# A change to a kernel

A Trainium2 kernel in raw Bass. Each change is traced through the code before it is run; then its result is given, and at the end why.

## The inputs

The reference program's inputs, by name, type and shape:

~~~text
x: float32 [6250, 256]
src: int32 [100000]
dst: int32 [100000]
L0_gnn_W_self: float32 [256, 256]
L0_gnn_W_neigh: float32 [256, 256]
L0_gnn_b: float32 [256]
L0_ffn_gamma: float32 [256]
L0_ffn_beta: float32 [256]
L0_ffn_Wr: float32 [256, 8]
L0_ffn_br: float32 [8]
L0_ffn_W1: float32 [8, 256, 512]
L0_ffn_b1: float32 [8, 512]
L0_ffn_W2: float32 [8, 512, 256]
L0_ffn_b2: float32 [8, 256]
~~~

## The kernel

This version passes the check below. Parts that the changes do not touch are left out, as marked.

~~~python
import math
from contextlib import ExitStack
import concourse.bass as bass
from concourse import mybir
P = 128
F32 = mybir.dt.float32
I32 = mybir.dt.int32
U32 = mybir.dt.uint32
ALU = mybir.AluOpType
ACT = mybir.ActivationFunctionType
AX = mybir.AxisListType
# ... lines 12 to 17 stand in the diff
XF = 3
XP = 6
XR = 9
XW = 3
# ... lines 22 to 25 left out
RAW = 6
DENSE_BLOCKS = (0, 3, 6, 9, 18, 27, 47)
# ... lines 28 to 39 left out
BLOCK_STEPS = {"turn": (0, 0), "copy": (1, 0), "product": (2, 1), "x1": (3, 1), "root": (3, 1), "normal": (4, 2),
               "store": (4, 2), "second": (5, 2), "turn_normal": (5, 3), "copy_normal": (6, 3), "router": (7, 4),
               "choose": (8, 4), "shares": (8, 4), "place": (9, 5), "slots": (10, 5), "count": (11, 6), "list": (12, 6),
               "scatter": (13, 7)}
TILE_STEPS = {"turn": (0, 0), "copy": (1, 0), "hidden": (2, 1), "bias": (3, 1), "gelu": (3, 1), "result": (4, 2),
              "weigh": (5, 2), "store": (7, 4), "add": (9, 5)}
DENSE_STEPS = {"hidden": (0, 0), "bias": (1, 0), "gelu": (1, 0), "result": (2, 1), "sum": (3, 1)}
def plan(NB, NG, NE):
    done_at = []
    for n in range(NB - 1):
        g = int((NG * GT * P * math.sqrt((NB - 1 - n) / NB) - 1024) // (GT * P))
# ... lines 51 to 89 left out
    dense_at = {step: [] for step in DENSE_STEPS}
# ... lines 91 to 101 left out
    tile_at["add"] = [max(tile_at["add"][:j + 1]) for j in range(len(tight))]
# ... lines 103 to 106 left out
        at = max(at, tile_at["add"][tiles - 1] + 4)
# ... lines 108 to 112 left out
def build(nc, x, src, dst, w_self, w_neigh, b_gnn, gamma, beta, w_r, b_r, w1, b1, w2, b2, out):
    NP, D = x.shape
    NB = NP // P
    NT = src.shape[1]
    NG = NT // GT
    DK = D // P
    NE, _, H = w1.shape
# ... lines 120 to 128 left out
    done_at, block_at, dense_at, lists, tile_at, list_of, order, merges = plan(NB, NG, NE)
    NJ = len(list_of)
    EARLY = NE * len(DENSE_BLOCKS)
# ... lines 132 to 137 left out
    rank = [n - sum(d < n for d in DENSE_BLOCKS) for n in range(NB)]
    for d, n in enumerate(DENSE_BLOCKS):
        assert n + 2 >= NB or dense_at["sum"][NE * d] < block_at["choose"][n + 2]
        assert d < 1 or dense_at["hidden"][NE * d - 1] <= block_at["copy_normal"][n]
    for step, of_tile in (("hidden", "hidden"), ("bias", "bias"), ("gelu", "gelu"), ("result", "result"), ("sum", "weigh")):
        slots_of = [tile_at[of_tile][i] if is_tile else dense_at[step][i] for is_tile, i in order]
# ... lines 144 to 146 left out
    END = max(tile_at["add"][-1] + 1, DENSE + NE + 1)
# ... lines 148 to 153 left out
    with ExitStack() as ctx:
        def sb(name, shape, dt=F32):
            return ctx.enter_context(nc.sbuf_tensor(name, shape, dt))
        def sem(name):
            return ctx.enter_context(nc.semaphore(name))
        bank = [ctx.enter_context(nc.psum_tensor(f"bank{i}", [P, 512], F32)) for i in range(8)]
        turned_b, hidden_b, result_b, sums_b, product_b, small_b = bank[2:8]
# ... lines 161 to 165 left out
        behind += XW * DK * H
        hid = [heap[:, behind + s * H:behind + (s + 1) * H].rearrange("p (k t) -> p k t", k=HK) for s in range(2)]
        assert behind + 2 * H <= NB * D
        agg = sb("agg", [P, NB + 1, D + 1])
# ... lines 170 to 175 stand in the diff
        bg_sb = sb("bg_sb", [P, D])
        wr_sb = sb("wr_sb", [P, DK, NE])
        br_sb = sb("br_sb", [P, NE])
        gb_sb = sb("gb_sb", [P, 2, DK])
# ... lines 180 to 183 left out
        ones = sb("ones", [P, P])
        iota = sb("iota", [P, P])
        iota_p = sb("iota_p", [P, 1])
        slots_of = sb("slots_of", [P, NB, 2], I32)
        slot_1 = sb("slot_1", [P, 2], I32)
        slot_2 = sb("slot_2", [P, 2], I32)
# ... lines 190 to 196 left out
        src_sb = sb("src_sb", [P, NT], I32)
        dst_i = sb("dst_i", [P, NT], I32)
        inside = sb("inside", [P, NT])
        target = sb("target", [P, NT])
        idx = sb("idx", [P, 1], I32)
# ... lines 202 to 209 stand in the diff
        claim = sb("claim", [1, NB - 1])
        stats = sb("stats", [P, NB, 6])
        mv = sb("mv", [P, NB, 2])
        rstd = sb("rstd", [P, NB])
# ... lines 214 to 235 left out
        cnt_i = sb("cnt_i", [1, NE], I32)
        full_i = sb("full_i", [1, NE], I32)
# ... lines 238 to 246 left out
        list_i = sb("list_i", [1, NJ_ALL, 2], I32)
        end_i = sb("end_i", [1, NE], I32)
        spread = [sb(f"spread{c}", [P, NE]) for c in range(2)]
        two_shares = sb("two_shares", [P, 2])
        dense_t = dst_i[:, 0:DK * P].bitcast(F32).rearrange("p (k t) -> p k t", k=DK)
        assert 2 * D + DK * P <= NT
        pair = [sb(f"pair{k}", [P, 2 * D]) for k in range(STAGE_BUFFERS - 1)]
        ring_flat = ring[:, :, :].rearrange("p a b -> p (a b)")
        merge_b = [dst_i[:, DK * P:DK * P + 2 * D].bitcast(F32), *(m[:, :] for m in pair)]
        merge_b += [ring_flat[:, k * 2 * D:(k + 1) * 2 * D] for k in range(GS * GT * (D + 1) // (2 * D))]
        merge_b += [onehot_flat[:, k * 2 * D:(k + 1) * 2 * D] for k in range(MERGE_BUFFERS - len(merge_b))]
# ... lines 258 to 263 left out
        in_scratch = NT // D
        y_out = [inside[:, s * D:(s + 1) * D] for s in range(in_scratch)] + [sb(f"y_out{s}", [P, D]) for s in range(in_scratch, XY)]
        small_in, dst_in, src_in, w2_in = (sem(n) for n in ("small_in", "dst_in", "src_in", "w2_in"))
        x_in = [sem(f"x_in{c}") for c in range(LC_N)]
        consts, agg_zero, ring_ones = (sem(n) for n in ("consts", "agg_zero", "ring_ones"))
# ... lines 269 to 279 stand in the diff
        class Pass:
            def __init__(self, name, planned):
                self.planned = planned
                def one(n):
# ... lines 284 to 290 stand in the diff
                self.x1_set = one("x1_set")
                self.moments = one("moments")
                self.root = one("root")
                self.normal = one("normal")
                self.second = one("second")
                self.normal_turned = one("normal_turned")
                self.normal_copied = one("normal_copied")
                self.routed = one("routed")
                self.lead_set = one("lead_set")
                self.shared = one("shared")
                self.chosen = one("chosen")
                self.placed = one("placed")
                self.acc_set = one("acc_set")
                self.rows_set = one("rows_set")
                self.counted = one("counted")
                self.listed = one("listed")
                self.ends_out = one("ends_out")
                self.row_turned = one("row_turned")
                self.row_copied = one("row_copied")
                self.hidden = one("hidden")
                self.biased = one("biased")
                self.gelu = one("gelu")
                self.result = one("result")
                self.y_set = one("y_set")
                self.y_put = ring_of("y_put", 2)
                self.c_degree = one("c_degree")
                self.c_sum = one("c_sum")
                self.c_scale = one("c_scale")
                self.c_choose = one("c_choose")
                self.c_place = one("c_place")
                self.c_list = one("c_list")
                self.c_y = one("c_y")
# ... lines 323 to 337 left out
        d_hidden, d_biased, d_gelu, d_result, d_sum, d_share, d_out = (
            sem(n) for n in ("d_hidden", "d_biased", "d_gelu", "d_result", "d_sum", "d_share", "d_out"))
        halved, merged = sem("halved"), sem("merged")
        taken = [sem(f"taken{k}") for k in range(MERGE_SEMS)]
        assert len(x_in) >= STAGE_BUFFERS and len(merges) - STAGE_MERGES <= MERGE_BUFFERS + STAGE_BUFFERS
        LAST = NB - 1
        block = ctx.enter_context(nc.Block())
        def group_row(t, i):
            if GS <= t < RAW:
                return rows[2 * (t - GS) + i // 2][:, i % 2, :]
            return ring[:, (t if t < GS else t - RAW + GS) % GS * GT + i, :]
# ... lines 349 to 376 left out
        def _(sp):
# ... lines 378 to 383 left out
            sp.dma_start(dst_i[:, :], dst).then_inc(dst_in, 16)
# ... lines 385 to 395 left out
            sp.dma_start(bg_sb[:, :], b_gnn.broadcast_to([P, D])).then_inc(small_in, 16)
            sp.dma_start(wr_sb[:, :, :], w_r.rearrange("(k p) n -> p k n", p=P)).then_inc(small_in, 16)
            sp.dma_start(br_sb[:, :], b_r.broadcast_to([P, NE])).then_inc(small_in, 16)
# ... lines 399 to 429 left out
            def store_dense(d):
                sp.wait_ge(d_sum, 2 * NE * (d + 1))
                sp.dma_start(nodes(out, NB - 1 - DENSE_BLOCKS[d]), x1_of(main, DENSE_BLOCKS[d])).then_inc(d_out, 16)
# ... lines 433 to 454 left out
            for t in range(END):
                if t in range(1, 2 * HK, 2):
                    k = t // 2
                    sp.wait_ge(summed, t)
                    sp.dma_start(w2_sb[:, k, :, :], w2[:, k * P:(k + 1) * P, :].rearrange("e p d -> p e d")).then_inc(w2_in, 16)
                if t == 2 * HK + 1:
                    sp.wait_ge(summed, t)
                    sp.dma_start(b1_sb[:, :, :], b1).then_inc(w2_in, 16)
                    sp.dma_start(b2_sb[:, :, :], b2.broadcast_to([P, NE * D]).rearrange("p (e d) -> p e d", e=NE)).then_inc(w2_in, 16)
# ... lines 464 to 466 left out
                for i in range(FILLS):
                    if t == 2 * HK + 2 + i // 2:
                        two = expert_out[2 * P * i:2 * P * (i + 1), :].rearrange("(p c) d -> p c d", c=2)
                        sp.dma_start(two, empty_row[:, 0:D].unsqueeze(1).broadcast_to([P, 2, D])).then_inc(trash_out, 16)
# ... lines 471 to 495 left out
            if DENSE_BLOCKS[-1] == LAST - 1:
                sp.wait_ge(added, NG)
# ... lines 498 to 500 left out
            sp.wait_ge(d_sum, 2 * (EARLY + NE))
# ... lines 502 to 504 left out
            sp.wait_ge(d_out, 16 * (len(DENSE_BLOCKS) + 1 + len([k for k in merge_buffer if k >= STAGE_BUFFERS])))
            sp.wait_ge(miss_ready, 1)
            n_miss = sp.value_load(missed_i[0:1, 0:1], min_val=0, max_val=2 * NT * P)
            with sp.If(n_miss > 0):
                sp.dma_start(dst_i[:, :], dst).then_inc(dst_in, 16)
# ... lines 510 to 533 left out
        def _(pool):
# ... lines 535 to 541 left out
            pool.memset(ones[:, :], 1.0).then_inc(consts, 1)
            pool.iota(iota[:, :], [[1, P]], base=0, channel_multiplier=0, **precise).then_inc(consts, 1)
            pool.iota(iota_p[:, :], [[0, 1]], base=0, channel_multiplier=1, **precise).then_inc(consts, 1)
            pool.iota(caps[:, :], [[SHARE, NE + 1]], base=0, channel_multiplier=0, **precise).then_inc(consts, 1)
            pool.iota(rows_128[:, :], [[P, P]], base=0, channel_multiplier=0, **precise).then_inc(consts, 1)
# ... lines 547 to 556 left out
            pool.affine_select(out=ident[:, :], in_=ones[:, :], compare_op=ALU.is_equal, fill=0.0,
                               base=0, pattern=[[-1, P]], channel_multiplier=1).then_inc(consts, 1)
            pool.affine_select(out=upper[:, :], in_=ones[:, :], compare_op=ALU.is_gt, fill=0.0,
                               base=0, pattern=[[1, P]], channel_multiplier=-1).then_inc(consts, 1)
            pool.memset(ring[:, :, D:D + 1], 1.0).then_inc(ring_ones, 1)
            for s in range(2 * (RAW - GS)):
                pool.memset(rows[s][:, :, D:D + 1], 1.0).then_inc(ring_ones, 1)
            def clear(lo, hi):
                for b in range(lo, hi):
                    pool.memset(agg[:, b, :], 0.0).then_inc(agg_zero, 1)
            def gather(t):
                g, q = NG - 1 - t, t % GS
                if t >= RAW:
                    pool.wait_ge(summed, (t - GS if t - GS >= RAW else t - RAW) + 1)
                if t >= GS:
                    pool.wait_ge(gathered[q], 16 * GT * (t // GS))
                for i in range(GT):
                    k = g * GT + i
                    pool.indirect_dma_start(group_row(t, i)[:, 0:D], None, x if t < RAW else table,
# ... lines 576 to 580 left out
                for c in range(2):
                    pool.indirect_dma_start(rows_tab, bass.IndirectOffsetOnAxis(slots_at(S, n)[:, c:c + 1], 0),
                                            rows[s][:, c, :], None).then_inc(S.scattered[s], 16)
            def take_rows(i):
# ... lines 585 to 591 stand in the diff
                tiles_put(hold, main, tiles)
                for c in range(2):
                    pool.indirect_dma_start(merge_b[k][:, c * D:(c + 1) * D], None, expert_out[0:NE * SHARE, :],
                                            bass.IndirectOffsetOnAxis(slots_at(main, n)[:, c:c + 1], 0)).then_inc(taken[i % MERGE_SEMS], 16)
# ... lines 596 to 598 left out
            pool.wait_ge(ring_ones, 1 + 2 * (RAW - GS))
            for c in range(LC_N - 2):
                if c < RAW:
# ... lines 602 to 605 left out
            for t in range(END):
                if RAW <= t < NG:
# ... lines 608 to 614 left out
            pool.wait_ge(miss_ready, 1)
            n_miss = pool.value_load(missed_i[0:1, 0:1], min_val=0, max_val=2 * NT * P)
            with pool.If(n_miss > 0):
                pool.wait_ge(dst_in, 32)
                pool.memset(ring[:, 0, D:D + 1], 1.0).then_inc(ring_ones, 1)
                with pool.Fori(0, NT) as t:
                    pool.wait_ge(m_sum, NB * t + 1)
                    pool.tensor_copy(idx[:, 0:1], src_sb[:, bass.ds(t, 1)]).then_inc(m_idx, 1)
                    pool.wait_ge(m_idx, t + 1)
                    pool.sem_inc(gate_pool, 1)
                    pool.indirect_dma_start(ring[:, 0, 0:D], None, table,
                                            bass.IndirectOffsetOnAxis(idx[:, 0:1], 0)).then_inc(m_gathered, 16)
# ... lines 627 to 641 left out
        def _(act):
# ... lines 643 to 653 left out
            def root_of(c):
                lo, hi = first_of[c], first_of[c + 1]
                act.wait_ge(var_ready, c + 1)
                act.activation(rstd[:, lo:hi], mv[:, lo:hi, 1], ACT.Sqrt, bias=eps_1[:, 0:1]).then_inc(root_ready, 1)
            def raw_root_of(t):
                lo, hi = t * GT, (t + 1) * GT
                act.wait_ge(var_ready, LC_N + t + 1)
                act.activation(rstd[:, lo:hi], mv[:, lo:hi, 1], ACT.Sqrt, bias=eps_1[:, 0:1]).then_inc(root_ready, 1)
            def raw_normal(t):
                act.wait_ge(stats_ready, LC_N + t + 1)
                for i in range(t * GT, (t + 1) * GT):
                    r = group_row(t, i - t * GT)[:, 0:D]
                    last = act.activation(r, r, ACT.Identity, bias=nmr[:, i:i + 1], scale=rstd[:, i:i + 1])
                last.then_inc(feat_ready, 1)
            root_of(0)
            for c in range(LC_N):
                lo, hi = first_of[c], first_of[c + 1]
                act.wait_ge(stats_ready, c + 1)
                for b in range(lo, hi):
                    act.activation(xs[:, b, :], xs[:, b, :], ACT.Identity, bias=nmr[:, b:b + 1],
                                   scale=rstd[:, b:b + 1]).then_inc(feat_ready, 1)
                    if b == (lo + hi) // 2 and c + 1 < LC_N:
                        root_of(c + 1)
# ... lines 677 to 691 stand in the diff
                act.copy(sums_t[S.slot(n, 2)][:, :, :], sums_b[:, :].rearrange("p (k t) -> p k t", k=2 * DK)).then_inc(S.sums_copied, 1)
            def root(S, n):
                s = S.slot(n, 2)
                hold(S.moments, n + 1)
                act.activation(nscale[s][:, :], nmv[s][:, 1:2], ACT.Sqrt, bias=eps_2[:, 0:1], scale=1.0 + EPS).then_inc(S.root, 1)
            def second_row(S, n):
                s = S.slot(S.nth(n), XP)
                hold(S.normal, n + 1)
                act.copy(rows[s][:, 1, 0:D], rows[s][:, 0, 0:D]).then_inc(S.second, 1)
            def copy_normal(S, n):
                hold(S.routed, S.freed(n, 2))
                hold(S.normal_turned, n + 1)
                if S.planned and n == 0:
                    act.wait_ge(small_in, 16 * 7)
                to = normal_t[S.slot(n, 2)]
                if S.planned and n in DENSE_BLOCKS:
                    to = dense_t
                    d = DENSE_BLOCKS.index(n)
                    hold(S.hidden, unit_of_dense[NE * d - 1] + 1 if d else 0)
                for k in range(DK):
                    last = act.activation(to[:, k, :], sums_b[:, k * P:(k + 1) * P], ACT.Identity,
                                          bias=gb_sb[:, 1, k:k + 1], scale=gb_sb[:, 0, k:k + 1])
                last.then_inc(S.normal_copied, 1)
# ... lines 715 to 718 left out
            def copy_row(S, j):
                s = S.slot(j, 2)
                if not S.planned or j >= 2:
                    hold(S.hidden, unit_of_tile[j - 2] + 1 if S.planned else j)
                hold(S.row_turned, j + 1)
                for k in range(DK):
                    last = act.activation(row_t[s][:, k, :], turned_b[:, k * P:(k + 1) * P], ACT.Identity,
                                          bias=gb_sb[:, 1, k:k + 1], scale=gb_sb[:, 0, k:k + 1])
                last.then_inc(S.row_copied, 1)
# ... lines 728 to 738 left out
            def dense_gelu(e):
                act.wait_ge(d_biased, e + 1)
                act.activation(hid[e % 2], hid[e % 2], ACT.Gelu).then_inc(d_gelu, 1)
                if e + XW < NE:
# ... lines 743 to 748 stand in the diff
                    if n < NB - 5:
                        copy_normal(main, n)
                for j in tiles_in(t, "copy"):
                    copy_row(main, j)
# ... lines 753 to 769 left out
            act.wait_ge(miss_ready, 1)
            n_miss = act.value_load(missed_i[0:1, 0:1], min_val=0, max_val=2 * NT * P)
# ... lines 772 to 789 left out
        def _(pe):
            def hold(s, v):
                if isinstance(v, int) and v == 0:
                    return
                pe.wait_ge(s, v)
                if not isinstance(v, int):
                    pe.sem_inc(gate_pe, 1)
# ... lines 797 to 803 stand in the diff
                    last = pe.transpose(to[:, k * P:(k + 1) * P], rows_of[:, k * P:(k + 1) * P], ident[:, :])
                return last
            def group(t):
                q = t % GS
                pe.wait_ge(hot_ready, t + 1)
# ... lines 809 to 820 stand in the diff
                hold(S.normal_copied, issued["normal"] if S.planned else n)
                issued["sums"] += 1
                hold(S.node_in[s], 32 * S.use(n, XF))
                hold(S.sums_copied, S.freed(n, 1))
                if S.planned:
                    pe.wait_ge(added, max(done_at[n] + 1, block_at["turn"][n] - 1))
                    turn(sums_b[:, 0:D], agg[:, b, 0:D])
                else:
                    hold(S.sums_set, n + 1)
                    turn(sums_b[:, 0:D], sums_again)
                turn(sums_b[:, D:2 * D], ff[s]).then_inc(S.sums_turned, 1)
            def product(S, n):
# ... lines 833 to 835 left out
                hold(S.c_choose, max(5 * issued["router"] - 4, 0) if S.planned else 5 * n)
                issued["product"] += 1
                if S.planned and n == 0:
                    pe.wait_ge(small_in, 16 * 7)
                for k in range(DK):
                    pe.matmul(product_b[:, D:2 * D], t[:, k, :], wn_sb[:, k, :], start=(k == 0), stop=(k == DK - 1))
                for k in range(DK):
                    last = pe.matmul(product_b[:, 0:D], t[:, DK + k, :], ws_sb[:, k, :], start=(k == 0), stop=(k == DK - 1))
                last.then_inc(S.produced, 1)
            def turn_normal(S, n):
                hold(S.normal, n + 1)
                hold(S.sums_copied, issued["sums"] if S.planned else n + 1)
                issued["normal"] += 1
                turn(sums_b, rows[S.slot(S.nth(n), XP)][:, 0, :]).then_inc(S.normal_turned, 1)
            def router(S, n):
                hold(S.normal_copied, n + 1)
                hold(S.x1_set, issued["product"] if S.planned else n + 1)
                issued["router"] += 1
                t = dense_t if S.planned and n in DENSE_BLOCKS else normal_t[S.slot(n, 2)]
                for k in range(DK):
                    last = pe.matmul(product_b[:, 0:NE], t[:, k, :], wr_sb[:, k, :],
                                     start=(k == 0), stop=(k == DK - 1))
                last.then_inc(S.routed, 1)
            def place(S, n):
# ... lines 860 to 864 left out
                pe.matmul(small_b[:, D + 16:D + 16 + NE], ones[:, :], placed_so_far[:, :], start=False, stop=True).then_inc(S.placed, 1)
            def count(S, c, n):
# ... lines 867 to 870 left out
                pe.matmul(small_b[0:1, D + 32:D + 32 + NE], ones[:, 0:1], placed_so_far[:, :], start=True, stop=True).then_inc(S.counted, 1)
# ... lines 872 to 875 left out
            def hidden(S, u, turned):
# ... lines 877 to 879 left out
                for c in range(HK):
                    for k in range(DK):
                        last = pe.matmul(hidden_b[:, c * P:(c + 1) * P], w1_of[w][:, k, c * P:(c + 1) * P],
                                         turned[:, k, :], start=(k == 0), stop=(k == DK - 1))
                last.then_inc(S.hidden, 1)
# ... lines 885 to 894 left out
            def results(S, j):
# ... lines 896 to 902 left out
                for k in range(HK):
                    last = pe.matmul(result_b[:, 0:D], hid[s][:, k, :],
                                     w2_sb[:, k, bass.ds(e, 1), :].rearrange("p o d -> p (o d)"), start=(k == 0), stop=(k == HK - 1))
                last.then_inc(S.result, 1)
            def early_result(u):
                hold(main.gelu, unit_of_dense[u] + 1)
                result_free(unit_of_dense[u])
                for k in range(HK):
                    last = pe.matmul(result_b[:, 0:D], hid[unit_of_dense[u] % 2][:, k, :], w2_sb[:, k, u % NE, :],
                                     start=(k == 0), stop=(k == HK - 1))
                last.then_inc(main.result, 1)
            dense_hidden_b, dense_result_b = (hidden_b, bank[0]), (result_b, bank[1])
            def dense_hidden(e):
# ... lines 916 to 922 left out
                for c in range(HK):
                    for k in range(DK):
                        last = pe.matmul(dense_hidden_b[e % 2][:, c * P:(c + 1) * P], w1_of[w][:, k, c * P:(c + 1) * P],
                                         normal_t[LAST % 2][:, k, :], start=(k == 0), stop=(k == DK - 1))
                last.then_inc(d_hidden, 1)
            def dense_result(e):
# ... lines 929 to 931 left out
                if e >= 2:
                    pe.wait_ge(d_sum, 2 * (EARLY + e - 1))
                for k in range(HK):
                    last = pe.matmul(dense_result_b[e % 2][:, 0:D], hid[e % 2][:, k, :], w2_sb[:, k, e, :],
# ... lines 936 to 941 stand in the diff
                    turn_row(main, j)
                for u in early_in(t, "hidden"):
                    if u % NE == 0:
                        pe.wait_ge(main.normal_copied, DENSE_BLOCKS[u // NE] + 1)
# ... lines 946 to 951 left out
                for n in routed_in(t, "place"):
                    place(main, n)
# ... lines 954 to 966 left out
                    early_result(u)
                for j in tiles_in(t, "result"):
                    if j == 0:
# ... lines 970 to 979 stand in the diff
                pe.wait_ge(ring_ones, 2 + 2 * (RAW - GS))
                with pe.Fori(0, NT) as t:
                    pe.wait_ge(m_gathered, 16 * (t + 1))
                    pe.sem_inc(gate_pe, 1)
                    with pe.Fori(0, NB) as w:
                        pe.wait_ge(m_hot, NB * t + w + 1)
                        pe.wait_ge(m_add, NB * t + w + 2)
                        pe.matmul(bank[0][:, 0:D + 1], onehot[:, 0, 0, :], ring[:, 0, :],
                                  start=True, stop=True).then_inc(m_sum, 1)
                pe.wait_ge(edges_done, 1)
                def finish_again(n):
# ... lines 991 to 994 left out
                    place(again, n)
# ... lines 996 to 1008 left out
        def _(dve):
# ... lines 1010 to 1016 left out
            def link(ins):
                links[0] += 1
                ins.then_inc(chain, 1)
                dve.wait_ge(chain, links[0])
            def linker(s, first, count):
                done = [0]
                def after(ins):
                    done[0] += 1
                    assert done[0] <= count
                    ins.then_inc(s, 1)
                    hold(s, first + done[0])
# ... lines 1028 to 1034 stand in the diff
                for b in range(lo, hi):
                    last = dve.bn_stats(stats[:, b, :], xs[:, b, :])
                link(last)
                for b in range(lo, hi):
                    last = dve.bn_aggr(mv[:, b, :], stats[:, b, :])
                last.then_inc(var_ready, 1)
            def raw_moments(t):
                lo, hi = t * GT, (t + 1) * GT
                dve.wait_ge(feat_ready, hi)
                dve.wait_ge(gathered[t % GS], 16 * GT * (t // GS + 1))
                for i in range(lo, hi):
                    last = dve.bn_stats(stats[:, i, :], group_row(t, i - lo)[:, 0:D])
                link(last)
                for i in range(lo, hi):
                    last = dve.bn_aggr(mv[:, i, :], stats[:, i, :])
                last.then_inc(var_ready, 1)
            moments_of(0)
            for c in range(LC_N):
                lo, hi = first_of[c], first_of[c + 1]
# ... lines 1054 to 1059 left out
                link(dve.reciprocal(rstd[:, lo:hi], rstd[:, lo:hi]))
                dve.scalar_tensor_tensor(out=nmr[:, lo:hi], in0=mv[:, lo:hi, 0], scalar=-1.0, in1=rstd[:, lo:hi],
                                         op0=ALU.mult, op1=ALU.mult).then_inc(stats_ready, 1)
            def raw_scales(t):
                lo, hi = t * GT, (t + 1) * GT
                dve.wait_ge(root_ready, LC_N + t + 1)
                link(dve.reciprocal(rstd[:, lo:hi], rstd[:, lo:hi]))
                dve.scalar_tensor_tensor(out=nmr[:, lo:hi], in0=mv[:, lo:hi, 0], scalar=-1.0, in1=rstd[:, lo:hi],
                                         op0=ALU.mult, op1=ALU.mult).then_inc(stats_ready, 1)
# ... lines 1069 to 1106 stand in the diff
                    f, g = NB - 1 - n, NG - 1 - done_at[n]
                    last = dve.tensor_copy(claim[:, f - 1:f], block_i[:, g:g + 1])
                link(last)
                link(dve.tensor_tensor(claim[:, :], claim[:, :], iota[0:1, 1:NB], ALU.is_ge))
                link(dve.tensor_reduce(fine[:, 1:2], claim[:, :], AX.X, ALU.add))
# ... lines 1112 to 1123 stand in the diff
                s = S.slot(n, 2)
                after = linker(S.c_degree, 3 * n, 3)
                if S.planned:
                    dve.wait_ge(added, min(block_at["turn"][n], NG))
                else:
                    dve.tensor_copy(sums_again, agg[:, bass.ds(b, 1), 0:D].rearrange("p o d -> p (o d)")).then_inc(S.sums_set, 1)
# ... lines 1130 to 1133 left out
                if S.planned and n == 0:
                    dve.wait_ge(small_in, 16 * 7)
                after(dve.tensor_tensor(x0, x0, bg_sb[:, :], ALU.add))
            def x1_sums(S, n):
# ... lines 1138 to 1140 left out
                after(dve.scalar_tensor_tensor(out=xf[s][:, :], in0=product_b[:, D:2 * D], scalar=ninv[s2][:, 0:1], in1=xf[s][:, :],
                                               op0=ALU.mult, op1=ALU.add))
                x1 = x1_of(S, n)
                dve.tensor_tensor(x1, xf[s][:, :], product_b[:, 0:D], ALU.add).then_inc(S.x1_set, 1)
# ... lines 1145 to 1147 left out
            def normal(S, n):
# ... lines 1149 to 1154 left out
                if S.planned and n == 0:
                    dve.wait_ge(summed, RAW)
                if S.planned and n - 1 in DENSE_BLOCKS:
                    hold(S.normal_turned, n)
                dve.tensor_scalar(rows[p][:, 0, 0:D], x1, nmv[s2][:, 0:1], nscale[s2][:, 0:1],
                                  ALU.subtract, ALU.mult).then_inc(S.normal, 1)
            def choose(S, n):
# ... lines 1162 to 1168 left out
                dve.tensor_tensor(lead[s][:, :], top[s][:, 0:1], top[s][:, 1:2], ALU.subtract).then_inc(S.lead_set, 1)
# ... lines 1170 to 1174 left out
            def slots(S, n, b):
# ... lines 1176 to 1187 left out
                dve.scalar_tensor_tensor(out=rows[s][:, :, D], in0=signs[:, :], scalar=share[s2][:, 0:1], in1=half[:, :],
                                         op0=ALU.mult, op1=ALU.add).then_inc(S.rows_set, 1)
            def hand_out(S, c, first, upto_n, whole):
# ... lines 1191 to 1232 left out
                dve.tensor_scalar(list_i[:, first:upto_n, 1], list_f[:, 1, 0:k], float(NE * CAP + (EMPTY - 1) * P), None, ALU.min).then_inc(S.listed, 1)
# ... lines 1234 to 1237 left out
            def share_claim():
# ... lines 1239 to 1246 left out
                dve.tensor_tensor(missed_i[:, :], late[:, k + 3:k + 4], n_missed[0:1, 1:2], ALU.add).then_inc(miss_ready, 1)
# ... lines 1248 to 1262 left out
            def weighted(S, j, e):
# ... lines 1264 to 1269 left out
                dve.tensor_scalar(y[:, :], y[:, :], row[S.slot(j, XR)][:, D:D + 1], None, ALU.mult).then_inc(S.y_set, 1)
            dense_hidden_b, dense_result_b = (hidden_b, bank[0]), (result_b, bank[1])
            def dense_shares(n, first):
# ... lines 1273 to 1276 left out
                after(dve.scalar_tensor_tensor(out=two_shares[:, :], in0=signs[:, :], scalar=share[s][:, 0:1], in1=half[:, :],
                                               op0=ALU.mult, op1=ALU.add))
                after(dve.tensor_scalar(spread[0][:, :], choice[s][:, 0, :], two_shares[:, 0:1], None, ALU.mult))
                after(dve.scalar_tensor_tensor(out=spread[1][:, :], in0=choice[s][:, 1, :], scalar=two_shares[:, 1:2],
                                               in1=spread[0][:, :], op0=ALU.mult, op1=ALU.add))
            def early_sum(u):
                y, e = x1_of(main, DENSE_BLOCKS[u // NE]), u % NE
                if u:
                    dve.wait_ge(d_sum, 2 * u)
                dve.scalar_tensor_tensor(out=y, in0=b2_sb[:, e, :], scalar=spread[1][:, e:e + 1], in1=y,
                                         op0=ALU.mult, op1=ALU.add).then_inc(d_sum, 1)
                dve.wait_ge(d_sum, 2 * u + 1)
                dve.wait_ge(main.result, unit_of_dense[u] + 1)
                dve.scalar_tensor_tensor(out=y, in0=result_b[:, 0:D], scalar=spread[1][:, e:e + 1], in1=y,
                                         op0=ALU.mult, op1=ALU.add).then_inc(d_sum, 1)
            def dense_bias(e):
# ... lines 1293 to 1297 left out
                dve.tensor_tensor(hid[e % 2], dense_hidden_b[e % 2][:, :].rearrange("p (k t) -> p k t", k=HK),
                                  b1_sb[:, e, :].unsqueeze(2).broadcast_to([P, HK, P]), ALU.add).then_inc(d_biased, 1)
            def dense_sum(e):
                y = x1_of(main, LAST)
                dve.wait_ge(d_sum, 2 * (EARLY + e))
                dve.scalar_tensor_tensor(out=y, in0=b2_sb[:, e, :], scalar=spread[1][:, e:e + 1], in1=y,
                                         op0=ALU.mult, op1=ALU.add).then_inc(d_sum, 1)
                dve.wait_ge(d_sum, 2 * (EARLY + e) + 1)
                dve.wait_ge(d_result, e + 1)
                dve.scalar_tensor_tensor(out=y, in0=dense_result_b[e % 2][:, 0:D], scalar=spread[1][:, e:e + 1], in1=y,
                                         op0=ALU.mult, op1=ALU.add).then_inc(d_sum, 1)
            def group_sums(t):
                hold(main.sums_turned, len([n for n in range(LAST) if block_at["turn"][n] <= t]))
                beside = [u for u in range(EARLY) if DENSE_BLOCKS[u // NE] == LAST - 1 and dense_at["sum"][u] <= t]
                if beside:
                    dve.wait_ge(d_sum, 2 * (beside[-1] + 1))
# ... lines 1314 to 1320 stand in the diff
                        g = NG - 1 - t
                        windows = load_values(mybir.EngineType.DVE, block_i[0:1, g - GS + 1:g + 1], NB - 1, **unchecked)
                        for i in range(GS):
                            window_of[t + i] = windows[GS - 1 - i]
                    if t + 2 < RAW:
                        raw_moments(t + 2)
                    if t + 2 < NG:
                        one_hots(t + 2)
                    if t + 2 < RAW:
                        raw_scales(t + 2)
# ... lines 1331 to 1337 stand in the diff
                for u in early_in(t, "bias"):
                    if u == 0:
                        dve.wait_ge(w2_in, 16 * (HK + 2))
# ... lines 1341 to 1359 left out
                for e in dense_in(t):
                    dense_bias(e)
                    if e == 0:
                        dense_shares(LAST, 3 * len(DENSE_BLOCKS))
# ... lines 1364 to 1367 left out
                for n in blocks_in(t, "x1"):
                    x1_sums(main, n)
                for u in early_in(t, "sum"):
                    if u % NE == 0:
                        dense_shares(DENSE_BLOCKS[u // NE], 3 * (u // NE))
                    if DENSE_BLOCKS[u // NE] == LAST - 1:
                        dve.wait_ge(added, t - 1)
# ... lines 1375 to 1381 stand in the diff
                for i in merges_in(t):
                    add_rows(i)
            for i in range(STAGE_MERGES + sum(MERGES_BESIDE), len(merges)):
                add_rows(i)
            n_miss = dve.value_load(missed_i[0:1, 0:1], min_val=0, max_val=2 * NT * P)
            with dve.If(n_miss > 0):
                dve.wait_ge(dst_in, 32)
                dve.tensor_copy(target[:, :], dst_i[:, :])
                for b in range(NB):
                    last = dve.memset(agg[:, b, :], 0.0)
                last.then_inc(m_add, 1)
                dve.wait_ge(m_add, 2)
                with dve.Fori(0, NT) as t:
                    with dve.Fori(0, NB) as w:
                        dve.wait_ge(m_sum, NB * t + w + 1)
                        dve.tensor_scalar(onehot[:, 0, 0, :], iota[:, :], target[:, bass.ds(t, 1)], None,
                                          ALU.is_equal).then_inc(m_hot, 1)
                        dve.wait_ge(m_hot, NB * t + w + 1)
                        m = target[:, bass.ds(t, 1)]
                        dve.tensor_scalar(m, m, float(-P), None, ALU.add)
                        dve.wait_ge(m_sum, NB * t + w + 2)
                        a = agg[:, bass.ds(w, 1), :].rearrange("p o d -> p (o d)")
                        dve.tensor_tensor(a, a, bank[0][:, 0:D + 1], ALU.add).then_inc(m_add, 1)
                        dve.wait_ge(m_add, NB * t + w + 3)
                dve.memset(placed_so_far[:, :], 0.0)
                dve.tensor_scalar(caps[:, :], caps[:, :], float(CAP // SHARE), None, ALU.mult)
# ... lines 1408 to 1467 left out
~~~

## The check

Each version is built for the chip and then run in the instruction-level simulator with its race detector on. The run must end, and the outputs must be finite and agree with the reference within bounds. A version can fail by a data race, a semaphore race, a deadlock, NaN or inf, wrong values, a read of memory that it has not written, or a refusal by the build. The simulator fills memory that was never written with NaN and refuses most reads of bytes that still belong to an earlier tile.

## Change 1, to the kernel above

~~~diff
--- before.py
+++ after.py
@@ -12,6 +12,7 @@
 EPS = 1e-5
 GT = 4
 GS = 4
+SPAN = P // GT
 LC = 7
 CHUNKS = (3, *[LC] * 6, 4)
 AHEAD = 5
@@ -170,6 +171,9 @@
         ring = sb("ring", [P, GS * GT, D + 1])
         onehot = sb("onehot", [P, GS, GT, P])
         onehot_flat = onehot[:, :, :, :].rearrange("p a b c -> p (a b c)")
+        tile_hot = [onehot_flat[:, q * P:(q + 1) * P].rearrange("p (i m) -> p i m", i=GT) for q in range(GS)]
+        node_hot = [onehot_flat[:, (GS + q) * P:(GS + q + 1) * P] for q in range(GS)]
+        partial = [onehot_flat[:, 2 * GS * P + s * (D + 1):2 * GS * P + (s + 1) * (D + 1)] for s in range(2)]
         sums_again = onehot_flat[:, GT * P:GT * P + D]
         ws_sb = sb("ws_sb", [P, DK, D])
         wn_sb = sb("wn_sb", [P, DK, D])
@@ -202,8 +206,12 @@
         base_i = sb("base_i", [P, NG], I32)
         block_i = sb("block_i", [1, NG], I32)
         in_first = sb("in_first", [P, NG])
-        base_f = in_first[0:1, :]
         in_second = sb("in_second", [P, NG])
+        place_i = in_second[:, :].bitcast(I32)
+        place = onehot_flat[:, 2 * GS * P + 2 * (D + 1):2 * GS * P + 2 * (D + 1) + NG]
+        in_span = sb("in_span", [P, 1])
+        reached = sb("reached", [P, 4])
+        tile_base = target[0:1, :]
         n_missed = sb("n_missed", [P, 2])
         missed_i = sb("missed_i", [1, 1], I32)
         fine = sb("fine", [1, 2])
@@ -269,11 +277,11 @@
         var_ready, root_ready, stats_ready, feat_ready = (sem(n) for n in ("var_ready", "root_ready", "stats_ready", "feat_ready"))
         table_out = sem("table_out")
         trash_out = sem("trash_out")
-        base_ready, base_bc, miss_sum, miss_bc, miss_ready = (
-            sem(n) for n in ("base_ready", "base_bc", "miss_sum", "miss_bc", "miss_ready"))
+        base_ready, ramp_products, miss_sum, miss_ready = (
+            sem(n) for n in ("base_ready", "ramp_products", "miss_sum", "miss_ready"))
         chain = sem("chain")
         gathered = [sem(f"gathered{q}") for q in range(GS)]
-        hot_ready, summed, added = (sem(n) for n in ("hot_ready", "summed", "added"))
+        hot_ready, summed, copied, moved, added = (sem(n) for n in ("hot_ready", "summed", "copied", "moved", "added"))
         m_idx, m_gathered, m_hot, m_sum, m_add, edges_done = (
             sem(n) for n in ("m_idx", "m_gathered", "m_hot", "m_sum", "m_add", "edges_done"))
         gate_pe, gate_act, gate_dve, gate_pool, gate_sp = (sem(f"gate_{n}") for n in ("pe", "act", "dve", "pool", "sp"))
@@ -284,7 +292,7 @@
                     return sem(f"{name}_{n}")
                 def ring_of(n, depth):
                     return [sem(f"{name}_{n}{s}") for s in range(depth if planned else 1)]
-                self.sums_set = one("sums_set")
+                self.sums_set = None if planned else one("sums_set")
                 self.sums_turned = one("sums_turned")
                 self.sums_copied = one("sums_copied")
                 self.produced = one("produced")
@@ -585,7 +593,7 @@
                 n, tiles, at = merges[i]
                 k = merge_buffer[i]
                 if k >= STAGE_BUFFERS:
-                    pool.wait_ge(summed, NG)
+                    pool.wait_ge(moved, NG)
                 else:
                     pool.wait_ge(x_in[k], 16 * (merge_use[i] + 1))
                 pool.wait_ge(taken[i % MERGE_SEMS], 32 * (i // MERGE_SEMS))
@@ -677,15 +685,20 @@
                 if c == LC_N - 2:
                     raw_root_of(0)
                     raw_root_of(1)
+            def copy_partial(t):
+                act.wait_ge(summed, t + 1)
+                if t >= 2:
+                    act.wait_ge(moved, t - 1)
+                act.copy(partial[t % 2], bank[0][:, 0:D + 1]).then_inc(copied, 1)
             raw_normal(0)
             raw_normal(1)
             raw_root_of(2)
             raw_root_of(3)
-            raw_normal(2)
-            raw_normal(3)
-            for t in range(4, RAW):
-                raw_root_of(t)
-                raw_normal(t)
+            for t in range(RAW - 2):
+                copy_partial(t)
+                raw_normal(t + 2)
+                if t + 4 < RAW:
+                    raw_root_of(t + 4)
             def copy_sums(S, n):
                 hold(S.produced, S.freed(n, 2))
                 hold(S.sums_turned, n + 1)
@@ -743,6 +756,8 @@
                     act.wait_ge(d_hidden, e + 1)
                     load_w1(e + XW)
             for t in range(END):
+                if RAW - 2 <= t < NG:
+                    copy_partial(t)
                 for n in blocks_in(t, "copy"):
                     copy_sums(main, n)
                 for n in blocks_in(t, "copy_normal"):
@@ -797,7 +812,12 @@
             pe.sem_inc(m_sum, 1)
             pe.wait_ge(consts, CONSTS)
             pe.wait_ge(base_ready, 1)
-            pe.matmul(product_b[:, 0:NG], ones[0:1, :], base_f, start=True, stop=True).then_inc(base_bc, 1)
+            pe.matmul(product_b[:, 0:NT // 2], ones[0:1, :], tile_base[:, 0:NT // 2], start=True, stop=True)
+            pe.matmul(sums_b[:, 0:NT // 2], ones[0:1, :], tile_base[:, NT // 2:NT], start=True, stop=True)
+            of_group = tile_base.rearrange("o (g i) -> o g i", i=GT)
+            for i in range(GT):
+                last = pe.matmul(hidden_b[i * SPAN:(i + 1) * SPAN, 0:NG], ones[0:1, 0:SPAN], of_group[:, :, i], start=True, stop=True)
+            last.then_inc(ramp_products, 1)
             pe.wait_ge(ring_ones, 1 + 2 * (RAW - GS))
             def turn(to, rows_of):
                 for k in range(DK):
@@ -809,12 +829,17 @@
                 if t < RAW:
                     pe.wait_ge(feat_ready, NB + t + 1)
                 pe.wait_ge(gathered[q], 16 * GT * (t // GS + 1))
-                if t >= 2:
-                    pe.wait_ge(added, t - 1)
+                if t >= 1:
+                    pe.wait_ge(copied, t)
                 for i in range(GT):
-                    last = pe.matmul(bank[t % 2][:, 0:D + 1], onehot[:, q, i, :], group_row(t, i),
-                                     start=(i == 0), stop=(i == GT - 1))
+                    last = pe.matmul(bank[0][i * SPAN:(i + 1) * SPAN, 0:D + 1], tile_hot[q][:, i, :], group_row(t, i),
+                                     start=True, stop=True)
                 last.then_inc(summed, 1)
+            def move(t):
+                pe.wait_ge(copied, t + 1)
+                if t >= 1:
+                    pe.wait_ge(added, t)
+                pe.matmul(bank[1][:, 0:D + 1], node_hot[t % GS], partial[t % 2], start=True, stop=True).then_inc(moved, 1)
             issued = {"sums": 0, "normal": 0, "product": 0, "router": 0, "count": 0}
             def turn_sums(S, n, b):
                 s = S.slot(n, XF)
@@ -936,6 +961,8 @@
                                      start=(k == 0), stop=(k == HK - 1))
                 last.then_inc(d_result, 1)
             for t in range(END):
+                if t < NG:
+                    group(t)
                 for n in blocks_in(t, "turn"):
                     turn_sums(main, n, NB - 1 - n)
                 for j in tiles_in(t, "turn"):
@@ -970,10 +997,10 @@
                         pe.wait_ge(w2_in, 16 * (HK + 2))
                     results(main, j)
                 if t < NG:
-                    group(t)
+                    move(t)
                 if t == 3:
                     pe.wait_ge(miss_sum, 1)
-                    pe.matmul(small_b[0:1, 0:1], n_missed[:, 0:1], ones[:, 0:1], start=True, stop=True).then_inc(miss_bc, 1)
+                    pe.matmul(small_b[0:1, 0:1], n_missed[:, 0:1], ones[:, 0:1], start=True, stop=True).then_inc(ramp_products, 1)
             pe.wait_ge(miss_ready, 1)
             n_miss = pe.value_load(missed_i[0:1, 0:1], min_val=0, max_val=2 * NT * P)
             with pe.If(n_miss > 0):
@@ -1028,7 +1055,7 @@
                 return after
             dve.sem_inc(m_add, 1)
             dve.wait_ge(dst_in, 16)
-            dve.tensor_copy(base_f, dst_i[0:1, :].rearrange("p (g t) -> p g t", t=GT)[:, :, 0]).then_inc(base_ready, 1)
+            dve.tensor_copy(tile_base, dst_i[0:1, :]).then_inc(base_ready, 1)
             def moments_of(c):
                 lo, hi = first_of[c], first_of[c + 1]
                 dve.wait_ge(x_in[c], 16)
@@ -1069,38 +1096,50 @@
             def one_hots(t):
                 g, q = NG - 1 - t, t % GS
                 if t >= GS:
-                    dve.wait_ge(summed, t - GS + 1)
-                dve.tensor_tensor(onehot[:, q, :, :], iota[:, :].unsqueeze(1).broadcast_to([P, GT, P]),
-                                  target[:, g * GT:(g + 1) * GT].unsqueeze(2).broadcast_to([P, GT, P]),
-                                  ALU.is_equal).then_inc(hot_ready, 1)
-            dve.wait_ge(base_bc, 1)
+                    dve.wait_ge(moved, t - GS + 1)
+                dve.tensor_tensor(tile_hot[q], iota[:, 0:SPAN].unsqueeze(1).broadcast_to([P, GT, SPAN]),
+                                  target[:, g * GT:(g + 1) * GT].unsqueeze(2).broadcast_to([P, GT, SPAN]), ALU.is_equal)
+                dve.tensor_scalar(node_hot[q], iota[:, :], place[:, g:g + 1], None, ALU.is_equal).then_inc(hot_ready, 1)
+            dve.wait_ge(ramp_products, 1)
             dve.wait_ge(consts, CONSTS)
-            link(dve.tensor_copy(base_i[:, :], product_b[:, 0:NG]))
-            by_group = inside[:, :].rearrange("p (g t) -> p g t", t=GT)
-            link(dve.tensor_tensor(by_group, dst_i[:, :].rearrange("p (g t) -> p g t", t=GT),
-                                   base_i[:, :].unsqueeze(2).broadcast_to([P, NG, GT]), ALU.subtract))
-            dve.tensor_scalar(dst_i[:, :], dst_i[:, :], P - 1, None, ALU.bitwise_and)
-            link(dve.tensor_scalar(target[:, :], inside[:, :], float(P), None, ALU.is_lt))
-            link(dve.scalar_tensor_tensor(out=inside[:, :], in0=inside[:, :], scalar=0.0, in1=target[:, :],
-                                          op0=ALU.is_ge, op1=ALU.mult))
+            link(dve.tensor_copy(idx[:, :], iota_p[:, :]))
+            link(dve.tensor_scalar(idx[:, :], idx[:, :], SPAN - 1, None, ALU.bitwise_and))
+            link(dve.tensor_copy(in_span[:, :], idx[:, :]))
+            link(dve.tensor_scalar(place_i, hidden_b[:, 0:NG], in_span[:, 0:1], None, ALU.add))
+            link(dve.tensor_scalar(place_i, place_i, P - 1, None, ALU.bitwise_and))
+            dve.tensor_copy(place[:, :], place_i)
             raw_scales(0)
             raw_scales(1)
-            link(dve.scalar_tensor_tensor(out=target[:, :], in0=dst_i[:, :], scalar=1.0, in1=inside[:, :],
-                                          op0=ALU.add, op1=ALU.mult))
-            link(dve.tensor_scalar(target[:, :], target[:, :], -1.0, None, ALU.add))
+            for h, of_half in ((0, product_b), (1, sums_b)):
+                lo, hi = h * (NT // 2), (h + 1) * (NT // 2)
+                dve.tensor_copy(base_i[:, h * (NG // 2):(h + 1) * (NG // 2)],
+                                of_half[:, 0:NT // 2].rearrange("p (g i) -> p g i", i=GT)[:, :, 0])
+                last = dve.tensor_tensor(target[:, lo:hi], dst_i[:, lo:hi], of_half[:, 0:NT // 2], ALU.subtract)
+            link(last)
             one_hots(0)
             one_hots(1)
             down = reach[:, :, :].rearrange("o j e -> o (j e)")[:, 0:NG]
             dve.memset(down, 0.0)
             link(dve.tensor_scalar(block_i[:, :], base_i[0:1, :], 7, None, ALU.arith_shift_right))
             link(dve.tensor_tensor(down[:, 1:NG], base_i[0:1, 1:NG], base_i[0:1, 0:NG - 1], ALU.is_lt))
-            link(dve.tensor_scalar(base_i[:, :], base_i[:, :], P - 1, None, ALU.bitwise_and))
-            link(dve.tensor_scalar(in_second[:, :], base_i[:, :], iota_p[:, 0:1], None, ALU.is_gt))
+            link(dve.tensor_scalar(place_i, base_i[:, :], P - 1, None, ALU.bitwise_and))
+            link(dve.tensor_scalar(in_second[:, :], place_i, iota_p[:, 0:1], None, ALU.is_gt))
             link(dve.tensor_scalar(in_first[:, :], in_second[:, :], -1.0, 1.0, ALU.mult, ALU.add))
             dve.wait_ge(agg_zero, NB + 1)
             def claims():
-                link(dve.tensor_scalar(inside[:, :], inside[:, :], -1.0, 1.0, ALU.mult, ALU.add))
-                link(dve.tensor_reduce(n_missed[:, 0:1], inside[:, :], AX.X, ALU.add))
+                link(dve.tensor_tensor(inside[:, :].rearrange("p (g t) -> p g t", t=GT), dst_i[:, :].rearrange("p (g t) -> p g t", t=GT),
+                                       base_i[:, :].unsqueeze(2).broadcast_to([P, NG, GT]), ALU.subtract))
+                dve.tensor_reduce(reached[:, 0:1], target[:, :], AX.X, ALU.max)
+                dve.tensor_reduce(reached[:, 1:2], target[:, :], AX.X, ALU.min)
+                dve.tensor_reduce(reached[:, 2:3], inside[:, :], AX.X, ALU.max)
+                link(dve.tensor_reduce(reached[:, 3:4], inside[:, :], AX.X, ALU.min))
+                link(dve.tensor_scalar(n_missed[:, 0:1], reached[:, 0:1], float(SPAN), None, ALU.is_ge))
+                link(dve.scalar_tensor_tensor(out=n_missed[:, 0:1], in0=reached[:, 1:2], scalar=0.0, in1=n_missed[:, 0:1],
+                                              op0=ALU.is_lt, op1=ALU.add))
+                link(dve.scalar_tensor_tensor(out=n_missed[:, 0:1], in0=reached[:, 2:3], scalar=float(P), in1=n_missed[:, 0:1],
+                                              op0=ALU.is_ge, op1=ALU.add))
+                link(dve.scalar_tensor_tensor(out=n_missed[:, 0:1], in0=reached[:, 3:4], scalar=0.0, in1=n_missed[:, 0:1],
+                                              op0=ALU.is_lt, op1=ALU.add))
                 link(dve.tensor_reduce(fine[:, 0:1], down, AX.X, ALU.add))
                 link(dve.tensor_tensor(n_missed[0:1, 0:1], n_missed[0:1, 0:1], fine[:, 0:1], ALU.add))
                 for n in range(NB - 1):
@@ -1112,12 +1151,12 @@
                 dve.tensor_tensor(n_missed[0:1, 0:1], n_missed[0:1, 0:1], fine[:, 1:2], ALU.add).then_inc(miss_sum, 1)
             def add_sums(t, blk):
                 g = NG - 1 - t
-                dve.wait_ge(summed, t + 1)
+                dve.wait_ge(moved, t + 1)
                 if t:
                     dve.wait_ge(added, t)
                 for n, mask in ((0, in_first), (1, in_second)):
                     a = agg[:, bass.ds(blk + n, 1), :].rearrange("p o d -> p (o d)")
-                    last = dve.scalar_tensor_tensor(out=a, in0=bank[t % 2][:, 0:D + 1], scalar=mask[:, g:g + 1],
+                    last = dve.scalar_tensor_tensor(out=a, in0=bank[1][:, 0:D + 1], scalar=mask[:, g:g + 1],
                                                     in1=a, op0=ALU.mult, op1=ALU.add)
                 last.then_inc(added, 1)
             def degrees(S, n, b):
@@ -1314,7 +1353,7 @@
                 add_sums(t - 1, window_of.pop(t - 1))
             of_tile, window_of = {}, {}
             for t in range(END):
-                if t == NG:
+                if t == NG or RAW <= t < NG:
                     group_sums(t)
                 if t < NG:
                     if t % GS == 0:
@@ -1331,7 +1370,7 @@
                 if t == 3:
                     claims()
                 if t == 5:
-                    dve.wait_ge(miss_bc, 1)
+                    dve.wait_ge(ramp_products, 2)
                     link(dve.tensor_copy(n_missed[0:1, 1:2], small_b[0:1, 0:1]))
                 for n in blocks_in(t, "normal"):
                     normal(main, n)
@@ -1375,7 +1414,7 @@
                     early_sum(u)
                 for j in tiles_in(t, "weigh"):
                     weighted(main, j, of_tile.pop(j))
-                if 1 <= t < NG:
+                if 1 <= t < RAW:
                     group_sums(t)
                 for n in blocks_in(t, "turn"):
                     degrees(main, n, NB - 1 - n)
~~~

### Trace

1. Hunks in order.
   - `SPAN = 32`.
   - `onehot_flat` is cut into `tile_hot`, `node_hot`, `partial` and `place`.
   - `place_i` aliases `in_second`; `reached` and `in_span` are added; `tile_base` lies in `target`.
   - Semaphores `copied`, `moved` and `ramp_products` come in; `base_bc` and `miss_bc` go.
   - `sums_set` is None in the planned pass.
   - `take_rows` waits on `moved`.
   - ACT gains `copy_partial` (bank 0 to `partial`).
   - PE's preamble writes `product_b`, `sums_b` and `hidden_b`; `group` uses only bank 0; `move` writes bank 1; `group(t)` goes to the top of a step and `move(t)` to the end.
   - DVE gets a new preamble, `claims` and `add_sums`. `group_sums(t)` goes to the top of a step for `RAW <= t < NG` and stays at the bottom for `1 <= t < RAW`.

2. Layout of `onehot_flat`: GS*GT*P = 2048 columns. `tile_hot` takes 0..511, `node_hot` 512..1023, `partial` 1024..1024+2(D+1), and `place` follows with NG columns. `sums_b[:, D:2 * D]` inside a 512-column bank gives D <= 256, so `place` starts at 1538 or lower and 510 columns remain. NG itself is not printed; NT//2 <= 512 is needed for a bank and would give NG <= 256. No overlap is seen.

3. Preamble operands. The K=1 matmuls into `hidden_b[i*32:(i+1)*32]` start at partitions 0, 32, 64 and 96, the starts the Trainium skill allows for column tiles. Is `tile_base` overwritten too soon? DVE writes `target` only after `dve.wait_ge(ramp_products, 1)`, which the last of the PE reads increments, and matmuls complete in order. `target = dst_i - of_half` has one PSUM input. `place` is copied without `link`, but `raw_scales(0)` and the later `link(last)` follow on DVE before `one_hots(0)` reads it, and DVE is strict FIFO. `ramp_products` reaches 1 in the preamble and 2 at PE step 3, both from PE.

4. Do the values agree? Partial row 32i+r holds node base(tile i)+r. `place` is that modulo 128, so `node_hot` puts it on the node's row and adds duplicates. A tile spanning more than 32 nodes, or a group spanning more than 128, shows in `reached` and takes the rerun. `in_second` is computed from `base_i & 127` as before. No wrong value is visible.

5. Buffer reuse. `group(t)` waits `copied >= t`, so bank 0 has been read. `move(t)` waits `added >= t`, so bank 1 has been read. `copy_partial(t)` waits `moved >= t-1`, so `partial[t%2]` is free. `one_hots(t)` waits `moved >= t-3`, which also covers `tile_hot`, since `move(t-4)` stands after `group(t-4)`. `take_rows` with `moved >= NG` covers ring, one-hots and partials. These orders hold.

6. First trips, for deadlock. ACT runs `raw_root_of(3)`, then `copy_partial(0)`. DVE at t=0 runs `raw_moments(2)`, `one_hots(2)`, `raw_scales(2)`; at t=1 it reaches `raw_scales(3)` with root 3 done, then `add_sums(0)` waits `moved >= 1`. PE `move(0)` needs `copied >= 1`, which ACT gives. Then `raw_normal(2)` and `raw_root_of(4)` wait for `raw_moments(4)` at DVE t=2, after `add_sums(0)`: available. The trips to t=5 go the same way. `add_sums(4)` is issued at the bottom of t=5 and `add_sums(5)` at the top of t=6, so none is skipped.

7. `dst_i` is now read at t=3 by `claims`, and `dense_t` aliases it. Could `copy_normal(0)` overwrite it early? `copy_normal` holds `normal_turned`, which follows DVE's `normal`, and `claims` stands before that on DVE with its read linked. Ordered.

8. What else does the moved `group_sums` wait for? It contains
   `beside = [u for u in range(EARLY) if DENSE_BLOCKS[u // NE] == LAST - 1 and dense_at["sum"][u] <= t]` and
   `dve.wait_ge(d_sum, 2 * (beside[-1] + 1))`.
   Is the list ever nonempty? `CHUNKS` sums to 3+42+4 = 49, and the chunk loop increments `feat_ready` once per block, while `group` counts raw groups from NB; so NB = 49, LAST = 48 and LAST-1 = 47, the last entry of `DENSE_BLOCKS`.

9. Who raises `d_sum` to 2(u+1)? Only `early_sum(u)`, on DVE, issued in the loop `for u in early_in(t, "sum")`, after `x1_sums`. In the old code, for t < NG, `group_sums(t)` stood after that loop, so a sum planned for step t had been issued before its own wait. Now, for RAW <= t < NG, `group_sums(t)` is the first thing in step t. Where `dense_at["sum"][u] == t`, `beside` already includes u, and DVE waits for an increment that its own later instruction gives. DVE issues in order, so that wait can never be met.

10. Do block 47's sums fall below NG? The plan's body is left out, but the printed lines bound it. Before `early_sum(u)` of this block stands `dve.wait_ge(added, t - 1)`; `added` ends at NG, so in a passing version t <= NG+1. A sum exactly at t = NG would already have hung, since the old code had `group_sums(NG)` at the top. So the sums lie below NG or at NG+1. There are NE of them sharing `result_b`, which makes a single step for all unlikely, and the `beside` clause itself only serves sums within the group steps. With the printed root formula, block 47 is done about NG/7 groups before the end, which leaves room for its choice and sums below NG. They cannot lie below RAW.

11. Another narrower point: `turn_normal` at PE step s holds `sums_copied` for a block turned at the same s. For a block before the last five, ACT's `copy_sums` stands in step s+1 behind `copy_partial(s+1)`, which waits for `group(s+1)`, later on PE. Two turns five steps apart would close that cycle. Whether the plan avoids it is in left-out lines.

12. Weighing: operands and values close. The self-wait of step 9 stops DVE at the first sum step of block 47 below NG, on every schedule; `moved` then stalls PE and ACT behind it. Step 11 may stop the run sooner, in the same class. The forecast is a hang. What remains uncertain is the unseen plan.

Verdict before the run: it deadlocks (chance of passing: 9 in 100).

### Result

The version deadlocked.

~~~text
DeadlockException: Deadlock detected!
simulate(): machine quiescent with 10 timeline(s) still parked — deadlock:
  Core 0: DVE waits for an instruction of its own.
  The program has branches, so an instruction said to be still to come may never run.
  Core 0: DVE is stuck at I-27779 (EventSemaphore, just before kernel.py:1159): d_sum (Sem247) is 96 and must be >= 98. DVE I-27831 (TensorScalarPtr, kernel.py:1325) would add 1, but comes 17 instructions after this wait, on the same engine; 31 more instructions would add to it.
  Core 0: PL is stuck at I-6637 (EventSemaphore, just before kernel.py:583): summed (Sem131) is 177 and must be >= 178. PE I-16804 (Matmult, kernel.py:835) would add 1, but comes 5 instructions after I-16797, where PE is stuck; 18 more instructions would add to it.
  Core 0: ACT is stuck at I-8961 (Activation, kernel.py:744): p_biased (Sem169) is 125 and must be >= 126. DVE I-27814 (TensorTensor, kernel.py:1299) would add 1, but comes 11 instructions after I-27779, where DVE is stuck; 19 more instructions would add to it.
  Core 0: SP is stuck at I-2853 (DMACopy, kernel.py:420): merged (Sem251) is 20 and must be >= 21. DVE I-27838 (TensorTensor, kernel.py:1293) would add 1, but comes 21 instructions after I-27779, where DVE is stuck; 22 more instructions would add to it.
  Core 0: PE is stuck at I-16797 (Matmult, kernel.py:842): added (Sem134) is 175 and must be >= 176. DVE I-27795 (TensorScalarPtr, kernel.py:1159) would add 1, but comes 4 instructions after I-27779, where DV
~~~

## Trying a fix

Steps 8 to 10 found it: the early `group_sums(t)` counts step t's own sums. `d_sum` stands at 96 and must be 98, so u = 48, block 47's first; `added` at 175 places DVE in step 176. The repair counts only issued sums, and makes them wait for the moved add.

~~~diff
--- before.py
+++ after.py
@@ -1348,5 +1348,5 @@
             def group_sums(t):
                 hold(main.sums_turned, len([n for n in range(LAST) if block_at["turn"][n] <= t]))
-                beside = [u for u in range(EARLY) if DENSE_BLOCKS[u // NE] == LAST - 1 and dense_at["sum"][u] <= t]
+                beside = [u for u in range(EARLY) if DENSE_BLOCKS[u // NE] == LAST - 1 and dense_at["sum"][u] < t]
                 if beside:
                     dve.wait_ge(d_sum, 2 * (beside[-1] + 1))
@@ -1411,5 +1411,5 @@
                         dense_shares(DENSE_BLOCKS[u // NE], 3 * (u // NE))
                     if DENSE_BLOCKS[u // NE] == LAST - 1:
-                        dve.wait_ge(added, t - 1)
+                        dve.wait_ge(added, min(t, NG))
                     early_sum(u)
                 for j in tiles_in(t, "weigh"):
~~~

With `< t` every `d_sum` increment that `group_sums(t)` awaits comes earlier on DVE. `add_sums(t - 1)` now precedes the early sum, so `min(t, NG)` is also reachable and restores the order against the latest write to `agg`. No space or semaphore is added. The risk is a fault hidden after step 176: the cycle of step 11, or a count in left-out lines that still assumes the old place of `group_sums`. Chance of passing: 77 in 100.

The patched version passed the check.

The run confirms that the patch cures the self-wait; the patched version was not run on a chip. The early `group_sums` call stays. The two hunks ran together, so neither is proven alone. That the stricter wait on `added` is needed rests on the left-out `x1_of`: the printed lines do not show whether block 47's row lies in `agg`. It keeps the earlier order of sum after latest add.

## Why change 1 failed

The deciding rule comes from the code and the message: a wait holds every later instruction of its queue, the one that would raise its semaphore included. The Trainium skill calls the VectorE queue strict FIFO, so a chip would hang too. Before the change, the position of `group_sums(t)` below the `early_sum(u)` loop made the inclusive `<= t` safe, since that step's sums had already been issued.

The trace in hindsight. The trace's forecast of a hang was right. Step 9 decided it, with step 8 naming block 47.

Step 12 is false in "`moved` then stalls PE and ACT": the message has PE waiting for `added` (175, needs 176) and ACT for `p_biased` (125, needs 126).

Step 6 is false where it has `raw_normal(2)` wait for `raw_moments(4)`: it waits for `stats_ready` from `raw_scales(2)`, issued at DVE t=0, and only `raw_root_of(4)` needs `raw_moments(4)`. The conclusion of that step does not change.

Step 10 rested partly on the left-out plan. The wait for 98 confirms a sum of block 47 below NG, one in that step. Step 11 also rested on left-out lines: the first run stopped elsewhere, and the patched version, with those lines unchanged, ran to its end, so that cycle was not met under this plan.

To carry over. When a call is moved earlier inside a step of an engine's loop, recheck each wait in it: a count such as an inclusive `<= t` may now demand an increment that the same engine issues later, or one that another engine gives only after such an instruction.
